# A change to a kernel

A Trainium2 kernel in raw Bass. Each change is traced through the code before it is run; then its result is given, and at the end why.

## The inputs

From the reference program:

~~~python
kernel_name = 'mk_adj_preln_d4_adj_r2_be23f4'
~~~

The reference program's inputs, by name, type and shape:

~~~text
x: float32 [16, 512, 384]
adj: bool [16, 512, 512]
L0_gnn_W: float32 [12, 384, 32]
L0_gnn_b: float32 [32]
L0_gnn_w_src: float32 [12, 32, 1]
L0_gnn_w_dst: float32 [12, 32, 1]
L0_gnn_H_w: float32 [384, 384]
L0_gnn_H_b: float32 [384]
L1_gnn_Wq: float32 [384, 384]
L1_gnn_bq: float32 [384]
L1_gnn_Wk: float32 [384, 384]
L1_gnn_bk: float32 [384]
L1_gnn_Wv: float32 [384, 384]
L1_gnn_bv: float32 [384]
L1_gnn_Wf: float32 [384, 384]
L1_gnn_bf: float32 [384]
L2_gnn_W: float32 [12, 384, 32]
L2_gnn_b: float32 [32]
L2_gnn_w_src: float32 [12, 32, 1]
L2_gnn_w_dst: float32 [12, 32, 1]
L2_gnn_H_w: float32 [384, 384]
L2_gnn_H_b: float32 [384]
L3_gnn_W: float32 [12, 384, 32]
L3_gnn_b: float32 [32]
L3_gnn_w_src: float32 [12, 32, 1]
L3_gnn_w_dst: float32 [12, 32, 1]
L3_gnn_H_w: float32 [384, 384]
L3_gnn_H_b: float32 [384]
~~~

## The kernel

This version passes the check below. Parts that the changes do not touch are left out, as marked.

~~~python
from contextlib import ExitStack
import concourse.bass as bass
from concourse import mybir
F32 = mybir.dt.float32
F32R = mybir.dt.float32r
BF16 = mybir.dt.bfloat16
U8 = mybir.dt.uint8
ALU = mybir.AluOpType
ACT = mybir.ActivationFunctionType
AX_X = mybir.AxisListType.X
P = 128
B = 16
N = 512
D = 384
NT = N // P
KC = D // P
H = 12
E = D // H
PAIRS = H // 2
MH = 6
MD = D // MH
EPS = 1e-5
NEG = -9000000000000000.0
Q0, Q1, Q2, Q3 = 0, 32, 64, 96
TASKS = 16
T_HNT, T_H = 0, 3
T_HT = (7, 9, 10)
T_Z = (8, 12, 13, 15)
T_SD, T_COL = 11, 14
SLOT_TASKS = ((0, 1, 2), (3, 4), (5, 6), (7, 8, 9, 10), (11, 12), (13, 14, 15))
UNITS = MH * NT
MPAIRS = MH // 2
MTASKS = (("hT", 0), ("hT", 1), ("hT", 2), ("q", 0), ("v", 0), ("k", 0), ("v", 1), ("q", 1), ("v", 2),
          ("k", 1), ("v", 3), ("q", 2), ("k", 2))
MT = len(MTASKS)
SPLIT = tuple(n for n, (kind, c) in enumerate(MTASKS) if kind in "qk")
TASK_AT = {10: 0, 11: 1, 12: 2, 13: 3, 14: 4, 16: 5, 17: 6, 19: 7, 21: 8, 22: 9}
LATE_AT = {0: 10, 1: 11, 3: 12}
AT_STATS = 5
TURN = 3
AT_PV = 9 + TURN
OUT_AT = {6: 0, 7: 1, 8: 2, 10: 3}
CUT = 11
def program(nc, x, adj, adj_t, gat_w, gat_bias, gat_ws, wq, wk, wv, wf, mha_bias, mha_bf, out, passes=("g0", "m", "g2")):
    ctx = ExitStack()
    with ctx:
        def sb(name, shape, dt=F32):
            return ctx.enter_context(nc.sbuf_tensor(name, shape, dt))
        def sem(name):
            return ctx.enter_context(nc.semaphore(name))
        xin = sb("xin", [P, 2, NT, D])
# ... lines 52 to 55 left out
        with nc.sbuf_tensor("gate", [P, 2, NT, D], F32) as gate:
            pass
        q_parts = sb("q_parts", [P, MH, N], F32R)
        with nc.sbuf_tensor("vals", [P, 2, NT, H, 64], F32) as vals:
# ... lines 60 to 69 left out
        ex = sb("ex", [P, NT, D])
# ... lines 71 to 74 left out
        maskb = sb("maskb", [P, 2, NT, N], U8)
        wcat = sb("wcat", [P, KC, 2 * D])
        wcol = sb("wcol", [P, KC, 2])
        wsd = sb("wsd", [P, KC, 64])
        wts_row = wts[0:1, :, :, :, :].rearrange("p r a t n -> p (r a t n)")
        biasf = wts_row[:, 0:6 * D].rearrange("p (k d) -> p k d", k=3)
# ... lines 81 to 84 left out
        ident = sb("ident", [P, P])
        sel = sb("sel", [P, H, P], F32R)
        st6 = sb("st6", [P, NT, 6])
        mv = sb("mv", [P, NT, 2])
# ... lines 89 to 91 left out
        rstd = sb("rstd", [P, NT])
        nmr = sb("nmr", [P, NT])
        dm = sb("dm", [P, 4])
        mwf = sb("mwf", [P, KC, D])
        negm = sb("negm", [P, 2, NT, N])
        mbias = sb("mbias", [P, 3, KC])
        nmax = sb("nmax", [P, 3])
        rsum = sb("rsum", [P, 3])
        rinv = sb("rinv", [P, 3])
        mwq, mwk = wcat[:, :, 0:D], wcat[:, :, D:2 * D]
        mwv = hb[:, 0:KC, :]
        mv_tile = skip
        probT = wts
        ctxT = thT
        scores = o1[:, 0, :, :].rearrange("p t d -> p (t d)").rearrange("p (r n) -> p r n", r=3)
        expd = ex[:, :, :].rearrange("p t d -> p (t d)").rearrange("p (r n) -> p r n", r=3)
        probs = hn1[:, :, :].rearrange("p t d -> p (t d)").rearrange("p (r n) -> p r n", r=3)
        banks = [ctx.enter_context(nc.psum_tensor(f"bank{i}", [P, 512], F32))[:, :] for i in range(8)]
        vbc, acc, back, ring = banks[0:4], banks[4], banks[5], banks[6:8]
        s_ps, pt_ps, ctx_ps, mring, out_ps = banks[0:2], banks[2:4], banks[4], banks[5:7], banks[7]
        x_in = [sem("x_in0"), sem("x_in1")]
        mask_in = [sem("mask_in0"), sem("mask_in1")]
        stored = sem("stored")
        w_in = sem("w_in")
        const_step = sem("const_step")
        waits_met = {e.engine: sem(n + "_waits_met") for n, e in (("dve", nc.vector), ("pool", nc.gpsimd), ("sp", nc.sync))}
        const_done = sem("const_done")
        wprep_pool = sem("wprep_pool")
        pool_const = sem("pool_const")
        bias_step = sem("bias_step")
        bias_done = sem("bias_done")
        bn_stats_done = sem("bn_stats_done")
        bn_aggr_done = sem("bn_aggr_done")
        var_ready = sem("var_ready")
        rstd_ready = sem("rstd_ready")
        nmr_ready = sem("nmr_ready")
        hn_ready = sem("hn_ready")
        xh_done = sem("xh_done")
        hn_used = sem("hn_used")
        gate_half = sem("gate_half")
        gate_prod = sem("gate_prod")
        gate_scaled = sem("gate_scaled")
        skip_ready = sem("skip_ready")
        task_done = sem("task_done")
        task_free = sem("task_free")
        dmax_done = sem("dmax_done")
        dmax_scaled = sem("dmax_scaled")
        dmax_ready = sem("dmax_ready")
        relu_sd = sem("relu_sd")
        rows_ready = sem("rows_ready")
        vhi_ready = sem("vhi_ready")
        vlo_ready = sem("vlo_ready")
        vals_ready = sem("vals_ready")
        vbc_done = sem("vbc_done")
        wts_ready = sem("wts_ready")
        acc_done = sem("acc_done")
        acc_free = sem("acc_free")
        back_done = sem("back_done")
        rcp_done = sem("rcp_done")
        o1_ready = sem("o1_ready")
        exp_done = sem("exp_done")
        elu_done = sem("elu_done")
        gated = sem("gated")
        res_ready = sem("res_ready")
        m_w_in = sem("m_w_in")
# ... lines 157 to 181 left out
        block = ctx.enter_context(nc.Block())
        def nodes(ap):
            return ap.rearrange("(t p) d -> p t d", p=P)
        def met(eng):
            eng.sem_inc(waits_met[eng.engine], 1)
        def earlier_pass(eng, graphs):
            if not isinstance(graphs, int) or graphs > 0:
                eng.wait_ge(stored, graphs * 16 + 1)
        def walk(eng, gat, mha):
            n = 0
            if "g0" in passes:
                gat(0, 0, x, 0)
                n += B
            if "m" in passes:
                mha(out if n else x, n)
                n += B
            if "g2" in passes:
                with eng.Fori(0, 2) as l:
                    gat(l * B + B, l + 1, out, n - B)
# ... lines 201 to 227 left out
            for p in range(3, PAIRS):
                slot(base + B - 2, 0, p, True, 1)
            for p in range(PAIRS):
                slot(base + B - 1, 1, p, True, 0)
            drain(base + B - 1, 1)
        @block.sync
        def _(sp):
            sp.sem_inc(stored, 1)
            def load_mask(s, src):
                sp.dma_start(maskb[:, s], src.rearrange("(t p) n -> p t n", p=P)).then_inc(mask_in[s], 16)
            def gat(base, layer, src, off):
                earlier_pass(sp, base + off)
                sp.dma_start(wcat[:, :, :], gat_w[layer].rearrange("(c p) n -> p c n", p=P)).then_inc(w_in, 16)
                sp.dma_start(wcol[:, :, :], gat_ws[layer].rearrange("(c p) s -> p c s", p=P)).then_inc(w_in, 16)
                sp.dma_start(biasf[:, 0, :], gat_bias[layer]).then_inc(w_in, 16)
                sp.dma_start(nb1[:, :], gat_bias[layer, 0, 0:P].rearrange("(p o) -> p o", o=1)).then_inc(w_in, 16)
                for s in range(2):
                    sp.dma_start(xin[:, s], nodes(src[s])).then_inc(x_in[s], 16)
                    load_mask(s, adj_t[s])
                def turn(i, k, s, more):
                    if more:
                        sp.wait_ge(skip_ready, i + 1)
                        met(sp)
                        sp.dma_start(xin[:, s], nodes(src[k + 2])).then_inc(x_in[s], 16)
                        sp.wait_ge(wts_ready, i * H + H)
                        met(sp)
                        load_mask(s, adj_t[k + 2])
                    sp.wait_ge(res_ready, i + 2)
                    met(sp)
                    sp.dma_start(nodes(out[k]), res[:, :, :]).then_inc(stored, 16)
                with sp.Fori(0, B // 2 - 1) as j:
                    for s in range(2):
                        turn(base + j * 2 + s, j * 2 + s, s, True)
                for s in range(2):
                    turn(base + B - 2 + s, B - 2 + s, s, False)
            def mha(src, before):
                earlier_pass(sp, before)
                for tile, w in ((mwq, wq), (mwk, wk), (mwv, wv), (mwf[:, :, :], wf)):
# ... lines 266 to 268 left out
                for s in range(2):
                    sp.dma_start(xin[:, s], nodes(src[s])).then_inc(x_in[s], 16)
                    load_mask(s, adj[s])
                sp.dma_start(res[:, :, :], nodes(src[0])).then_inc(m_x_in, 16)
                def turn(i, s, more):
                    if more:
                        sp.wait_ge(m_hn_ready, i + 1)
                        met(sp)
                        sp.dma_start(xin[:, s], nodes(src[i + 2])).then_inc(x_in[s], 16)
                        sp.wait_ge(m_negm_ready, i + 1)
                        met(sp)
                        load_mask(s, adj[i + 2])
                    sp.wait_ge(m_out_read, i * NT + NT + 1)
                    met(sp)
                    sp.dma_start(nodes(out[i]), res[:, :, :]).then_inc(stored, 16)
                def next_x(i):
                    sp.wait_ge(stored, (i + before) * 16 + 17)
                    met(sp)
                    sp.dma_start(res[:, :, :], nodes(src[i + 1])).then_inc(m_x_in, 16)
                with sp.Fori(0, B // 2 - 1) as j:
                    for s in range(2):
                        turn(j * 2 + s, s, True)
                        next_x(j * 2 + s)
                turn(B - 2, 0, False)
                next_x(B - 2)
                turn(B - 1, 1, False)
            walk(sp, gat, mha)
            total = {"g0": B, "g2": 2 * B, "m": B}
            sp.wait_ge(stored, 16 * sum(total[q] for q in passes) + 1)
        @block.tensor
        def _(pe):
            pe.wait_ge(const_done, 1)
            pe.sem_inc(back_done, 1)
            pe.sem_inc(m_pv_done, 1)
            pe.sem_inc(m_out_done, 1)
            def task(i, s, k):
                bank = ring[k % 2]
                if not (isinstance(i, int) and i == 0 and k < 2):
                    pe.wait_ge(task_free, i * TASKS + k - 1)
                if k < T_H:
                    if k == 0:
                        pe.wait_ge(hn_ready, i + 1)
                    for t in range(NT):
                        last = nc.tensor.transpose(bank[:, t * P:(t + 1) * P], hn[:, t, k * P:(k + 1) * P], ident[:, :])
                elif k < T_HT[0] or k in T_Z:
                    is_h = k < T_HT[0]
                    t = k - T_H if is_h else T_Z.index(k)
                    cols = slice(0, D) if is_h else slice(D, 2 * D)
                    if k == T_H:
                        pe.wait_ge(task_free, i * TASKS + T_H)
                    nc.tensor.matmul(bank[:, 0:D], onesb[:, :], brow[:, cols], start=True, stop=False)
                    for c in range(KC):
                        last = nc.tensor.matmul(bank[:, 0:D], hnT[:, c, t * P:(t + 1) * P], wcat[:, c, cols],
                                                start=False, stop=c == KC - 1)
                elif k in T_HT:
                    c = T_HT.index(k)
                    if c == 0:
                        pe.wait_ge(task_free, i * TASKS + k)
                    for t in range(NT):
                        last = nc.tensor.transpose(bank[:, t * P:(t + 1) * P], hb[:, t, c * P:(c + 1) * P], ident[:, :])
                elif k == T_SD:
                    pe.wait_ge(task_free, i * TASKS + T_SD)
                    for c in range(KC):
                        last = nc.tensor.matmul(bank[0:64, :], wsd[:, c, :], thT[:, c, :], start=c == 0, stop=c == KC - 1)
                else:
                    pe.wait_ge(rows_ready, i + 1)
                    for t in range(NT):
                        last = nc.tensor.transpose(bank[:, t * P:(t + 1) * P], rows[:, t * P:(t + 1) * P], ident[:, :])
                last.then_inc(task_done, 1)
            def broadcast_v(i, s, a):
                if a == 0:
                    pe.wait_ge(vlo_ready, i + 1)
                if not (isinstance(i, int) and i == 0 and a < 4):
                    pe.wait_ge(wts_ready, i * H + a - 3)
                nc.tensor.matmul(vbc[a % 4][:, :], sel[:, a, :], vparts[:, s, :], start=True, stop=True).then_inc(vbc_done, 1)
            def weighted_sums(i, s, p):
                pe.wait_ge(vals_ready, i + 1)
                pe.wait_ge(wts_ready, i * H + 2 * p + 2)
                if not (isinstance(i, int) and i == 0 and p < 1):
                    pe.wait_ge(acc_free, i * PAIRS + p + 1)
                for t in range(NT):
                    for a in range(2):
                        last = nc.tensor.matmul(acc[64 * a:64 * a + 64, :], vals[:, s, t, 2 * p + a, :],
                                                wts[:, p % 2, a, t, :], start=t == 0, stop=t == NT - 1,
                                                tile_position=(0, 64 * a))
                last.then_inc(acc_done, 1)
            def turn_back(i, p):
                pe.wait_ge(acc_free, i * PAIRS + p + 2)
                if not (isinstance(i, int) and i == 0 and p < 1):
                    pe.wait_ge(o1_ready, i * PAIRS + p + 1)
                for t in range(NT):
                    last = nc.tensor.transpose(back[:, t * P:(t + 1) * P], accT[:, p % 2, t * P:(t + 1) * P], ident[:, :])
                last.then_inc(back_done, 1)
            def gat(base, layer, src, off):
                pe.wait_ge(w_in, 64 * (layer + 1))
                pe.wait_ge(wprep_pool, layer + 1)
                pe.wait_ge(bias_done, layer + 1)
                def pre(i, s):
                    for k in range(TASKS):
                        task(i, s, k)
                    broadcast_v(i, s, 0)
                    broadcast_v(i, s, 1)
                def slot(i, s, p, prev, nxt):
                    if p >= 1:
                        weighted_sums(i, s, p - 1)
                    elif prev:
                        weighted_sums(i - 1, 1 - s, PAIRS - 1)
                    if p < PAIRS - 1:
                        broadcast_v(i, s, 2 * p + 2)
                        broadcast_v(i, s, 2 * p + 3)
                    for n, k in enumerate(SLOT_TASKS[p]):
                        if nxt:
                            task(i + 1, 1 - s, k)
                        if n == 0 and p >= 1:
                            turn_back(i, p - 1)
                        elif n == 0 and prev:
                            turn_back(i - 1, PAIRS - 1)
                    if p == PAIRS - 1 and nxt:
                        broadcast_v(i + 1, 1 - s, 0)
                        broadcast_v(i + 1, 1 - s, 1)
                def drain(i, s):
                    weighted_sums(i, s, PAIRS - 1)
                    turn_back(i, PAIRS - 1)
                gat_slots(pe, base, pre, slot, drain)
            def mha(src, before):
                pe.wait_ge(m_w_in, 16 * 6)
                pe.wait_ge(m_bias_done, 1)
                def mtask(i, s, n):
# ... lines 397 to 413 left out
                    else:
                        w = mwq if kind == "q" else mwk
                        if n == SPLIT[0]:
                            pe.wait_ge(m_task_free, i * MT + KC)
                        for k in range(KC):
                            last = nc.tensor.matmul(bank[:, :], w[:, k, c * P:(c + 1) * P], hnT[:, k, :],
                                                    start=k == 0, stop=k == KC - 1)
                    last.then_inc(m_task_done, 1)
                def score(i, u):
                    h, t = u // NT, u % NT
                    if u % 8 == 0:
                        pe.wait_ge(m_split, i * len(SPLIT) + 2 * (h // 2) + 2)
                        pe.wait_ge(m_k_doubled, i * MPAIRS + h // 2 + 1)
                    if not (isinstance(i, int) and i == 0 and u < 2):
                        pe.wait_ge(m_masked, i * UNITS + u - 1)
                    for part in range(2):
                        last = nc.tensor.matmul(s_ps[u % 2][:, :], q_parts[:, h, t * P:(t + 1) * P], k_parts[:, part, h, :],
                                                start=part == 0, stop=part == 1)
                    last.then_inc(m_score_done, 1)
                def turn_probs(i, u):
                    pe.wait_ge(m_prob_ready, i * UNITS + u + 1)
                    if not (isinstance(i, int) and i == 0 and u < 2):
                        pe.wait_ge(m_probT_ready, i * UNITS + u - 1)
                    for k in range(NT):
                        last = nc.tensor.transpose(pt_ps[u % 2][:, k * P:(k + 1) * P], probs[:, u % 3, k * P:(k + 1) * P], ident[:, :])
                    last.then_inc(m_turned, 1)
# ... lines 440 to 451 left out
                def project(i, t):
                    if t == 0:
                        pe.wait_ge(m_ctx_ready, i * MPAIRS + MPAIRS + 1)
                    pe.wait_ge(m_out_read, i * NT + t + 1)
                    nc.tensor.matmul(out_ps[:, 0:D], onesb[:, :], brow[:, 0:D], start=True, stop=False)
                    for c in range(KC):
                        last = nc.tensor.matmul(out_ps[:, 0:D], ctxT[:, c, t * P:(t + 1) * P], mwf[:, c, :],
                                                start=False, stop=c == KC - 1)
                    last.then_inc(m_out_done, 1)
                def pre(i, s):
                    for n in range(MT):
                        mtask(i, s, n)
                    score(i, 0)
# ... lines 465 to 483 left out
                def drain(i, s):
                    for u in range(UNITS - TURN, UNITS):
                        turn_probs(i, u)
                    context(i, s, 2)
                    for t in range(NT):
                        project(i, t)
                mha_units(pe, pre, at, drain)
            walk(pe, gat, mha)
        @block.scalar
        def _(act):
            act.sem_inc(acc_free, 1)
            act.sem_inc(m_ctx_ready, 1)
            act.wait_ge(const_done, 1)
            def normalize(i, s):
                act.wait_ge(nmr_ready, i + 1)
                act.wait_ge(hn_used, i) if not (isinstance(i, int) and i == 0) else None
                for t in range(NT):
                    last = nc.scalar.activation(hn[:, t, :], xin[:, s, t, :], ACT.Relu, bias=nmr[:, t:t + 1], scale=rstd[:, t:t + 1])
                last.then_inc(hn_ready, 1)
            def empty(i, s, k):
                bank = ring[k % 2]
                act.wait_ge(task_done, i * TASKS + k + 1)
                if k < T_H:
                    last = nc.scalar.activation(hnT[:, k, :], bank[:, :], ACT.Copy)
                elif k < T_HT[0]:
                    if k == T_H and not (isinstance(i, int) and i == 0):
                        act.wait_ge(vals_ready, i)
                    last = nc.scalar.activation(hb[:, k - T_H, :], bank[:, 0:D], ACT.Copy)
                elif k in T_Z:
                    if k == T_Z[0] and not (isinstance(i, int) and i == 0):
                        act.wait_ge(res_ready, i)
                    last = nc.scalar.activation(gate[:, s, T_Z.index(k), :], bank[:, 0:D], ACT.Tanh, scale=0.5)
                elif k in T_HT:
                    last = nc.scalar.activation(thT[:, T_HT.index(k), :], bank[:, :], ACT.Tanh, bias=nb1[:, :])
                elif k == T_SD:
                    act.wait_ge(dmax_ready, i + 1)
                    nc.scalar.activation(rows[Q1:Q1 + H, :], bank[Q1:Q1 + H, :], ACT.Exp, bias=dm[Q1:Q1 + H, 1:2], scale=0.8)
                    nc.scalar.activation(rows[Q2:Q2 + H, :], bank[Q1:Q1 + H, :], ACT.Exp, bias=dm[Q1:Q1 + H, 2:3], scale=0.2)
                    last = nc.scalar.activation(rr[0:H, :], bank[0:H, :], ACT.Relu, bias=dm[0:H, 0:1])
                else:
                    nc.scalar.activation(ucol[:, s, :, :], bank.rearrange("p (t c) -> p t c", t=NT)[:, :, Q1:Q1 + H], ACT.Copy)
                    nc.scalar.activation(dcol[:, :, :], bank.rearrange("p (t c) -> p t c", t=NT)[:, :, Q2:Q2 + H], ACT.Copy)
                    last = nc.scalar.activation(vals[:, s, :, :, E], bank.rearrange("p (t c) -> p t c", t=NT)[:, :, Q2:Q2 + H], ACT.Copy)
                last.then_inc(task_free, 1)
                if k == T_SD:
                    act.wait_ge(task_free, i * TASKS + T_SD + 1)
                    nc.scalar.activation(rows[0:H, :], rr[0:H, :], ACT.Exp, scale=-0.8).then_inc(rows_ready, 1)
                    act.wait_ge(rows_ready, i + 1)
                    nc.scalar.activation(vparts[0:H, s, :], rows[0:H, :], ACT.Copy).then_inc(vhi_ready, 1)
            def copy_acc(i, p):
                act.wait_ge(acc_done, i * PAIRS + p + 1)
                if not (isinstance(i, int) and i == 0 and p < 2):
                    act.wait_ge(back_done, i * PAIRS + p)
                nc.scalar.activation(accT[:, p % 2, :], acc[:, :], ACT.Copy).then_inc(acc_free, 1)
            def exps(i, s):
                act.wait_ge(o1_ready, i * PAIRS + PAIRS + 1)
                if not (isinstance(i, int) and i == 0):
                    act.wait_ge(res_ready, i + 1)
                nc.scalar.activation(ex[:, :, :], o1[:, s, :, :], ACT.Exp, bias=minus1[:, :]).then_inc(exp_done, 1)
            def gat(base, layer, src, off):
                act.wait_ge(bias_done, layer + 1)
                def pre(i, s):
                    normalize(i, s)
                    for k in range(TASKS):
                        empty(i, s, k)
                    normalize(i + 1, 1 - s)
                def slot(i, s, p, prev, nxt):
                    if p == 2 and prev:
                        exps(i - 1, 1 - s)
                    if p >= 1:
                        copy_acc(i, p - 1)
                    elif prev:
                        copy_acc(i - 1, PAIRS - 1)
                    if nxt:
                        for k in SLOT_TASKS[p]:
                            empty(i + 1, 1 - s, k)
                    if nxt == 2 and p == 5:
                        normalize(i + 2, s)
                def drain(i, s):
                    copy_acc(i, PAIRS - 1)
                    exps(i, s)
                gat_slots(act, base, pre, slot, drain)
            def mha(src, before):
                act.wait_ge(m_bias_done, 1)
                def normalize(i, s, tiles=range(NT)):
                    act.wait_ge(m_nmr_ready, i + 1)
                    for t in tiles:
                        last = nc.scalar.activation(hn[:, t, :], xin[:, s, t, :], ACT.Relu, bias=nmr[:, t:t + 1], scale=rstd[:, t:t + 1])
                    if tiles[-1] == NT - 1:
                        last.then_inc(m_hn_ready, 1)
                def empty(i, s, n):
                    kind, c = MTASKS[n]
                    bank = mring[n % 2]
                    act.wait_ge(m_task_done, i * MT + n + 1)
                    if kind == "hT":
                        last = nc.scalar.activation(hnT[:, c, :], bank[:, :], ACT.Copy)
                    elif kind == "v":
                        last = nc.scalar.activation(mv_tile[:, s, c, :], bank[:, 0:D], ACT.Copy)
                    else:
                        for a in range(2):
                            own = slice(64 * a, 64 * a + 64)
                            if kind == "q":
                                last = nc.scalar.activation(q_parts[own, 2 * c + a, :], bank[own, :], ACT.Identity,
                                                            bias=mbias[own, 0, c:c + 1])
                            else:
                                for to in (slice(0, 64), slice(64, P)):
                                    last = nc.scalar.activation(k_parts[to, 0, 2 * c + a, :], bank[own, :], ACT.Identity,
                                                                bias=mbias[own, 1, c:c + 1])
                    last.then_inc(m_task_free, 1)
                def double_low(i, n):
                    c = MTASKS[n][1]
                    act.wait_ge(m_split, i * len(SPLIT) + SPLIT.index(n) + 1)
                    for a in range(2):
                        own, other = slice(64 * a, 64 * a + 64), slice(64 * (1 - a), 64 * (1 - a) + 64)
                        last = nc.scalar.activation(k_parts[other, 1, 2 * c + a, :],
                                                    k_parts[own, 1, 2 * c + a, :].bitcast(F32), ACT.Copy)
                    last.then_inc(m_k_doubled, 1)
                def exp(i, u):
                    act.wait_ge(m_masked, i * UNITS + u + 1)
                    if not (isinstance(i, int) and i == 0 and u < 3):
                        act.wait_ge(m_prob_ready, i * UNITS + u - 2)
                    r = u % 3
                    nc.scalar.activation(expd[:, r, :], scores[:, r, :], ACT.Exp, bias=nmax[:, r:r + 1], scale=-1.0,
                                         accum_out=rsum[:, r:r + 1]).then_inc(m_exp_done, 1)
                def copy_ctx(i, q):
                    act.wait_ge(m_pv_done, i * MPAIRS + q + 2)
                    if q == 0:
                        act.wait_ge(m_out_done, i * NT + 1)
                    nc.scalar.activation(ctxT[:, q, :], ctx_ps[:, :], ACT.Identity, bias=mbias[:, 2, q:q + 1]).then_inc(m_ctx_ready, 1)
                def pre(i, s):
                    normalize(i, s)
                    for n in range(MT):
                        empty(i, s, n)
                        if MTASKS[n][0] == "k":
                            double_low(i, n)
                def at(i, s, u, prev, nxt):
# ... lines 620 to 638 left out
                    elif prev and u == AT_PV + 16 - UNITS:
                        copy_ctx(i - 1, 2)
                mha_units(act, pre, at, lambda i, s: copy_ctx(i, 2))
            walk(act, gat, mha)
        @block.vector
        def _(dve):
# ... lines 645 to 656 left out
            def ln_stats(s, loads, n, stats_done, aggr_done, var_done):
                dve.wait_ge(x_in[s], loads)
                for t in range(NT):
                    last = nc.vector.bn_stats(st6[:, t, :], xin[:, s, t, :])
                last.then_inc(stats_done, 1)
                dve.wait_ge(stats_done, n)
                met(dve)
                for t in range(NT):
                    last = nc.vector.bn_aggr(mv[:, t, :], st6[:, t, :])
                last.then_inc(aggr_done, 1)
                dve.wait_ge(aggr_done, n)
                nc.vector.tensor_scalar(veps[:, :], mv[:, :, 1], EPS, None, ALU.add).then_inc(var_done, 1)
            def bias_rows(layer):
                n = [layer * 6]
                def link(ins):
                    n[0] = n[0] + 1
                    ins.then_inc(bias_step, 1)
                    dve.wait_ge(bias_step, n[0])
                dve.wait_ge(w_in, 64 * (layer + 1))
                nc.vector.memset(vals[:, :, :, :, :], 0.0)
                nc.vector.tensor_scalar(nb1[:, :], nb1[:, :], -1.0, -1.0, ALU.mult, ALU.add)
                link(nc.vector.tensor_scalar(biasf[:, 0, 0:D], biasf[:, 0, 0:D], 1.0, None, ALU.add))
                link(nc.vector.tensor_copy(brow[0:1, :], biasf[:, 0, :]))
                link(nc.vector.tensor_tensor(biasf[:, 1, :], biasf[:, 0, :], brow[0:1, :], ALU.subtract))
                link(nc.vector.tensor_copy(biasp[:, 0, :], biasf[:, 1, :]))
                link(nc.vector.tensor_tensor(biasf[:, 2, :], biasf[:, 1, :], biasp[:, 0, :], ALU.subtract))
                link(nc.vector.tensor_copy(brow[Q1:Q1 + 1, :], biasp[:, 0, :]))
                nc.vector.tensor_copy(brow[Q2:Q2 + 1, :], biasf[:, 2, :]).then_inc(bias_done, 1)
            def neg_mean(i):
                dve.wait_ge(rstd_ready, i + 1)
                nc.vector.scalar_tensor_tensor(out=nmr[:, :], in0=mv[:, :, 0], scalar=-1.0, in1=rstd[:, :],
                                               op0=ALU.mult, op1=ALU.mult).then_inc(nmr_ready, 1)
            def dmax(i):
                sd = ring[T_SD % 2]
                dve.wait_ge(task_done, i * TASKS + T_SD + 1)
                nc.vector.tensor_reduce(dm[Q1:Q1 + H, 0:1], sd[Q1:Q1 + H, :], AX_X, ALU.max).then_inc(dmax_done, 1)
                dve.wait_ge(dmax_done, i + 1)
                nc.vector.tensor_scalar(dm[Q1:Q1 + H, 1:2], dm[Q1:Q1 + H, 0:1], -0.8, None, ALU.mult)
                nc.vector.tensor_scalar(dm[Q1:Q1 + H, 2:3], dm[Q1:Q1 + H, 0:1], -0.2, None, ALU.mult)
                nc.vector.tensor_copy(dm[0:H, 0:1], dm[Q1:Q1 + H, 0:1]).then_inc(dmax_ready, 1)
            def v_low(i, s):
                dve.wait_ge(vhi_ready, i + 1)
                nc.vector.tensor_tensor(vparts[Q1:Q1 + H, s, :], rows[0:H, :], vparts[0:H, s, :].bitcast(F32),
                                        ALU.subtract).then_inc(vlo_ready, 1)
            def values(i, s):
                dve.wait_ge(task_free, i * TASKS + T_COL + 1)
                nc.vector.tensor_tensor(vals[:, s, :, :, 0:E], hb[:, :, :].rearrange("p t (a e) -> p t a e", e=E),
                                        dcol[:, :, :].unsqueeze(3).to_broadcast([P, NT, H, E]),
                                        ALU.mult).then_inc(vals_ready, 1)
            def weights(i, s, a):
                dve.wait_ge(vbc_done, i * H + a + 1)
                if a % 2 == 0 and not (isinstance(i, int) and i == 0 and a < 4):
                    dve.wait_ge(acc_done, i * PAIRS + a // 2 - 1)
                for t in range(NT):
                    last = nc.vector.scalar_tensor_tensor(out=wts[:, a // 2 % 2, a % 2, t, :], in0=vbc[a % 4][:, :],
                                                          scalar=ucol[:, s, t, a:a + 1], in1=maskb[:, s, t, :],
                                                          op0=ALU.max, op1=ALU.mult)
                last.then_inc(wts_ready, 1)
            def divide(i, s, p):
                g = i * PAIRS + p + 1
                b4 = back.rearrange("p (t a c) -> p t a c", t=NT, a=2)
                dve.wait_ge(back_done, g + 1)
                nc.vector.reciprocal(rcp[:, :, :], b4[:, :, :, E]).then_inc(rcp_done, 1)
                dve.wait_ge(rcp_done, g)
                nc.vector.tensor_tensor(o1[:, s, :, 2 * p * E:(2 * p + 2) * E].rearrange("p t (a e) -> p t a e", e=E),
                                        b4[:, :, :, 0:E], rcp[:, :, :].unsqueeze(3).to_broadcast([P, NT, 2, E]),
                                        ALU.mult).then_inc(o1_ready, 1)
            def finish(i, s, off):
                dve.wait_ge(exp_done, i + 1)
                nc.vector.scalar_tensor_tensor(out=ex[:, :, :], in0=ex[:, :, :], scalar=1.0, in1=o1[:, s, :, :],
                                               op0=ALU.min, op1=ALU.max).then_inc(elu_done, 1)
                dve.wait_ge(elu_done, i + 1)
                dve.wait_ge(skip_ready, i + 1)
                nc.vector.tensor_tensor(ex[:, :, :], ex[:, :, :], gate[:, s, :, :], ALU.mult).then_inc(gated, 1)
                dve.wait_ge(gated, i + 1)
                dve.wait_ge(stored, (i + off) * 16 + 1)
                nc.vector.tensor_tensor(res[:, :, :], ex[:, :, :], skip[:, s, :, :], ALU.add).then_inc(res_ready, 1)
            def gat(base, layer, src, off):
                bias_rows(layer)
                def nth(i, s):
                    return 8 * (i + off - s) + 16
                def pre(i, s):
                    dve.wait_ge(mask_in[s], nth(i, s))
                    stats(i, s)
                    neg_mean(i)
                    dmax(i)
                    v_low(i, s)
                    values(i, s)
                    stats(i + 1, 1 - s)
                    neg_mean(i + 1)
                def stats(i, s):
                    ln_stats(s, nth(i, s), i + 1, bn_stats_done, bn_aggr_done, var_ready)
                def slot(i, s, p, prev, nxt):
                    if p == 0 and prev:
                        dve.wait_ge(mask_in[s], nth(i, s))
                    weights(i, s, 2 * p)
                    if p >= 2:
                        divide(i, s, p - 2)
                    elif prev:
                        divide(i - 1, 1 - s, PAIRS + p - 2)
                    if p == 4 and nxt == 2:
                        stats(i + 2, s)
                    if p == 5 and nxt == 2:
                        neg_mean(i + 2)
                    if p == 5 and nxt:
                        v_low(i + 1, 1 - s)
                    weights(i, s, 2 * p + 1)
                    if p == 4 and nxt:
                        dmax(i + 1)
                    if p == 2 and prev:
                        finish(i - 1, 1 - s, off)
                    if p == 5 and nxt:
                        values(i + 1, 1 - s)
                def drain(i, s):
                    divide(i, s, PAIRS - 2)
                    divide(i, s, PAIRS - 1)
                    finish(i, s, off)
                gat_slots(dve, base, pre, slot, drain)
            def mha(src, before):
                dve.wait_ge(m_w_in, 16 * 6)
                made = [0]
                def link(ins):
                    made[0] += 1
                    ins.then_inc(m_bias_step, 1)
                    dve.wait_ge(m_bias_step, made[0])
# ... lines 782 to 788 left out
                nc.vector.tensor_copy(brow[Q2:Q2 + 1, 0:D], biasf[:, 2, 0:D]).then_inc(m_bias_done, 1)
                def stats(i, s):
                    ln_stats(s, 8 * (i + before - s) + 16, i + 1, m_stats_done, m_aggr_done, m_var_ready)
                def neg_mean(i):
                    dve.wait_ge(m_rstd_ready, i + 1)
                    nc.vector.scalar_tensor_tensor(out=nmr[:, :], in0=mv[:, :, 0], scalar=-1.0, in1=rstd[:, :],
                                                   op0=ALU.mult, op1=ALU.mult).then_inc(m_nmr_ready, 1)
# ... lines 796 to 812 left out
                def masked(i, s, u):
                    if u == 0:
                        dve.wait_ge(m_negm_ready, i + 1)
                    dve.wait_ge(m_score_done, i * UNITS + u + 1)
                    if not (isinstance(i, int) and i == 0 and u < 3):
                        dve.wait_ge(m_exp_done, i * UNITS + u - 2)
                    met(dve)
                    r = u % 3
                    nc.vector.tensor_tensor_reduce(out=scores[:, r, :], in0=s_ps[u % 2][:, :], in1=negm[:, s, u % NT, :],
                                                   scale=-1.0, scalar=3e38, op0=ALU.add, op1=ALU.min,
                                                   accum_out=nmax[:, r:r + 1]).then_inc(m_masked, 1)
                def invert(i, u):
                    dve.wait_ge(m_exp_done, i * UNITS + u + 1)
                    if not (isinstance(i, int) and i == 0 and u < 3):
                        dve.wait_ge(m_prob_ready, i * UNITS + u - 2)
                    nc.vector.reciprocal(rinv[:, u % 3:u % 3 + 1], rsum[:, u % 3:u % 3 + 1]).then_inc(m_rinv_ready, 1)
                def copy_probT(i, s, u):
                    h, t = u // NT, u % NT
                    q = h // 2
                    dve.wait_ge(m_turned, i * UNITS + u + 1)
                    if u % 8 == 0 and not (isinstance(i, int) and i == 0 and q < 2):
                        dve.wait_ge(m_pv_done, i * MPAIRS + q)
                    nc.vector.tensor_copy(probT[:, (s + q) % 2, h % 2, :, t * P:(t + 1) * P],
                                          pt_ps[u % 2].rearrange("p (k n) -> p k n", k=NT)).then_inc(m_probT_ready, 1)
                def residual(i, t):
                    dve.wait_ge(m_out_done, i * NT + t + 2)
                    if t == 0:
                        dve.wait_ge(m_x_in, i * 16 + 16)
                    nc.vector.tensor_tensor(res[:, t, :], out_ps[:, 0:D], res[:, t, :], ALU.add).then_inc(m_out_read, 1)
                def pre(i, s):
                    dve.wait_ge(mask_in[s], 8 * (i + before - s) + 16)
                    stats(i, s)
                    neg_mean(i)
                    for n in SPLIT:
                        split(i, n)
                def at(i, s, u, prev, nxt):
# ... lines 849 to 865 left out
                    if nxt and u == AT_STATS:
                        stats(i + 1, 1 - s)
                    if nxt and u == AT_STATS + 1:
                        neg_mean(i + 1)
                def drain(i, s):
                    invert(i, UNITS - 1)
                    for u in range(UNITS - TURN - 1, UNITS):
                        copy_probT(i, s, u)
                    for t in range(NT):
                        residual(i, t)
                mha_units(dve, pre, at, drain)
            walk(dve, gat, mha)
        @block.gpsimd
        def _(pool):
            made = [0]
            def link(ins):
                made[0] += 1
                ins.then_inc(pool_const, 1)
                pool.wait_ge(pool_const, made[0])
            selF = ex[:, :, :].rearrange("p t (a c) -> p (t a) c", c=P)
            link(nc.gpsimd.memset(ident[:, :], 0.0))
            link(nc.gpsimd.memset(selF, 0.0))
            link(nc.gpsimd.memset(wsd[:, :, :], 0.0))
            link(nc.gpsimd.memset(mhalf[:, :], -0.5))
            link(nc.gpsimd.affine_select(out=ident[:, :], in_=ident[:, :], compare_op=ALU.not_equal, fill=1.0,
                                         base=0, pattern=[[-1, P]], channel_multiplier=1))
            for q in (Q0, Q1):
                link(nc.gpsimd.affine_select(out=selF, in_=selF, compare_op=ALU.not_equal, fill=1.0, base=-q,
                                             pattern=[[-1, H], [0, P]], channel_multiplier=1))
            link(nc.gpsimd.tensor_copy(sel[:, :, :], selF))
            pool.wait_ge(const_step, 2)
            pool.sem_inc(const_done, 1)
            def rsqrt(i):
                pool.wait_ge(var_ready, i + 1)
                nc.gpsimd.tensor_tensor(rstd[:, :], veps[:, :], mhalf[:, :], ALU.pow).then_inc(rstd_ready, 1)
            def skip_early(i, s):
                pool.wait_ge(hn_ready, i + 1)
                if not (isinstance(i, int) and i == 0):
                    pool.wait_ge(res_ready, i)
                nc.gpsimd.tensor_tensor(skip[:, s, :, :], xin[:, s, :, :], hn[:, :, :], ALU.add).then_inc(xh_done, 1)
                if not (isinstance(i, int) and i == 0):
                    pool.wait_ge(skip_ready, i)
                    met(pool)
                nc.gpsimd.tensor_scalar(hn1[:, :, :], hn[:, :, :], 1.0, 1.0, ALU.add, ALU.mult).then_inc(hn_used, 1)
            def skip_late(i, s):
                pool.wait_ge(task_free, i * TASKS + T_Z[-1] + 1)
                pool.wait_ge(hn_used, i + 1)
                met(pool)
                nc.gpsimd.tensor_scalar(gate[:, s, :, :], gate[:, s, :, :], 0.5, 0.5, ALU.mult, ALU.add).then_inc(gate_half, 1)
                pool.wait_ge(gate_half, i + 1)
                nc.gpsimd.tensor_tensor(hn1[:, :, :], hn1[:, :, :], gate[:, s, :, :], ALU.mult).then_inc(gate_prod, 1)
                pool.wait_ge(gate_prod, i + 1)
                pool.wait_ge(xh_done, i + 1)
                nc.gpsimd.tensor_tensor(skip[:, s, :, :], skip[:, s, :, :], hn1[:, :, :], ALU.subtract).then_inc(skip_ready, 1)
            def gat(base, layer, src, off):
                pool.wait_ge(w_in, 64 * (layer + 1))
                met(pool)
                for c in range(KC):
                    for j in range(4):
                        a = 4 * c + j
                        last = nc.gpsimd.tensor_copy(wsd[32 * j:32 * j + 32, c, a:a + 33:32], wcol[32 * j:32 * j + 32, c, :])
                last.then_inc(wprep_pool, 1)
                pool.wait_ge(wprep_pool, layer + 1)
                def pre(i, s):
                    rsqrt(i)
                    skip_early(i, s)
                    rsqrt(i + 1)
                def slot(i, s, p, prev, nxt):
                    if p == 4 and nxt == 2:
                        rsqrt(i + 2)
                    if p == 0:
                        skip_late(i, s)
                    if p == 1 and nxt:
                        skip_early(i + 1, 1 - s)
                gat_slots(pool, base, pre, slot, lambda i, s: None)
            def mha(src, before):
                pool.wait_ge(m_w_in, 16 * 6)
                def rsqrt(i):
                    pool.wait_ge(m_var_ready, i + 1)
                    nc.gpsimd.tensor_tensor(rstd[:, :], veps[:, :], mhalf[:, :], ALU.pow).then_inc(m_rstd_ready, 1)
                def mask(i, s):
                    pool.wait_ge(mask_in[s], 8 * (i + before - s) + 16)
                    met(pool)
                    nc.gpsimd.tensor_scalar(negm[:, s, :, :], maskb[:, s, :, :], -1.0, -NEG, ALU.add, ALU.mult).then_inc(m_negm_ready, 1)
                def scale(i, u):
                    r = u % 3
                    pool.wait_ge(m_rinv_ready, i * UNITS + u + 1)
                    if not (isinstance(i, int) and i == 0 and u < 3):
                        pool.wait_ge(m_turned, i * UNITS + u - 2)
                    met(pool)
                    nc.gpsimd.tensor_scalar(probs[:, r, :], expd[:, r, :], rinv[:, r:r + 1], 1.0, ALU.mult, ALU.mult).then_inc(m_prob_ready, 1)
                def pre(i, s):
                    mask(i, s)
                    rsqrt(i)
                def at(i, s, u, prev, nxt):
                    if u >= 1:
                        scale(i, u - 1)
                    elif prev:
                        scale(i - 1, UNITS - 1)
                    if nxt and u == AT_STATS:
                        rsqrt(i + 1)
                    if nxt and u == AT_PV + 1:
                        mask(i + 1, 1 - s)
                mha_units(pool, pre, at, lambda i, s: scale(i, UNITS - 1))
            walk(pool, gat, mha)
def layout(inputs):
    import numpy as np
    def a(name):
        return np.asarray(inputs[name])
    gat = ("L0_gnn_", "L2_gnn_", "L3_gnn_")
    adj = a("adj")
    return {
# ... lines 978 to 981 left out
        "gat_bias": np.stack([np.concatenate([np.tile(a(g + "b"), H), a(g + "H_b")])[None] for g in gat]),
# ... lines 983 to 987 left out
def kernel(**inputs):
    import numpy as np
    import concourse.bacc as bacc
    from concourse import mybir as mb
    from concourse.bass_utils import run_bass_kernel_spmd
    arrays = layout(inputs)
    nc = bacc.Bacc("TRN2", target_bir_lowering=False, num_devices=1)
    aps = [nc.dram_tensor(n, v.shape, mb.dt.from_np(v.dtype), kind="ExternalInput").ap() for n, v in arrays.items()]
    out = nc.dram_tensor("out", (B, N, D), mb.dt.float32, kind="ExternalOutput").ap()
    program(nc, *aps, out)
    r = run_bass_kernel_spmd(nc, [arrays], core_ids=[0])
    return np.asarray(r.results[0]["out"])
~~~

## The check

Each version is built for the chip and then run in the instruction-level simulator with its race detector on. The run must end, and the outputs must be finite and agree with the reference within bounds. A version can fail by a data race, a semaphore race, a deadlock, NaN or inf, wrong values, a read of memory that it has not written, or a refusal by the build. The simulator fills memory that was never written with NaN and refuses most reads of bytes that still belong to an earlier tile.

## Change 1, to the kernel above

~~~diff
--- before.py
+++ after.py
@@ -106,6 +106,7 @@
         scores = o1[:, 0, :, :].rearrange("p t d -> p (t d)").rearrange("p (r n) -> p r n", r=3)
         expd = ex[:, :, :].rearrange("p t d -> p (t d)").rearrange("p (r n) -> p r n", r=3)
         probs = hn1[:, :, :].rearrange("p t d -> p (t d)").rearrange("p (r n) -> p r n", r=3)
+        selF = ex[:, :, :].rearrange("p t (a c) -> p (t a) c", c=P)
         banks = [ctx.enter_context(nc.psum_tensor(f"bank{i}", [P, 512], F32))[:, :] for i in range(8)]
         vbc, acc, back, ring = banks[0:4], banks[4], banks[5], banks[6:8]
         s_ps, pt_ps, ctx_ps, mring, out_ps = banks[0:2], banks[2:4], banks[4], banks[5:7], banks[7]
@@ -116,6 +117,7 @@
         const_step = sem("const_step")
         waits_met = {e.engine: sem(n + "_waits_met") for n, e in (("dve", nc.vector), ("pool", nc.gpsimd), ("sp", nc.sync))}
         const_done = sem("const_done")
+        sel_ready = sem("sel_ready")
         wprep_pool = sem("wprep_pool")
         pool_const = sem("pool_const")
         bias_step = sem("bias_step")
@@ -141,6 +143,7 @@
         rows_ready = sem("rows_ready")
         vhi_ready = sem("vhi_ready")
         vlo_ready = sem("vlo_ready")
+        vals_cleared = sem("vals_cleared")
         vals_ready = sem("vals_ready")
         vbc_done = sem("vbc_done")
         wts_ready = sem("wts_ready")
@@ -237,13 +240,14 @@
                 sp.dma_start(maskb[:, s], src.rearrange("(t p) n -> p t n", p=P)).then_inc(mask_in[s], 16)
             def gat(base, layer, src, off):
                 earlier_pass(sp, base + off)
+                sp.dma_start(xin[:, 0], nodes(src[0])).then_inc(x_in[0], 16)
                 sp.dma_start(wcat[:, :, :], gat_w[layer].rearrange("(c p) n -> p c n", p=P)).then_inc(w_in, 16)
                 sp.dma_start(wcol[:, :, :], gat_ws[layer].rearrange("(c p) s -> p c s", p=P)).then_inc(w_in, 16)
                 sp.dma_start(biasf[:, 0, :], gat_bias[layer]).then_inc(w_in, 16)
                 sp.dma_start(nb1[:, :], gat_bias[layer, 0, 0:P].rearrange("(p o) -> p o", o=1)).then_inc(w_in, 16)
-                for s in range(2):
-                    sp.dma_start(xin[:, s], nodes(src[s])).then_inc(x_in[s], 16)
-                    load_mask(s, adj_t[s])
+                load_mask(0, adj_t[0])
+                sp.dma_start(xin[:, 1], nodes(src[1])).then_inc(x_in[1], 16)
+                load_mask(1, adj_t[1])
                 def turn(i, k, s, more):
                     if more:
                         sp.wait_ge(skip_ready, i + 1)
@@ -298,6 +302,7 @@
         @block.tensor
         def _(pe):
             pe.wait_ge(const_done, 1)
+            pe.wait_ge(sel_ready, 1)
             pe.sem_inc(back_done, 1)
             pe.sem_inc(m_pv_done, 1)
             pe.sem_inc(m_out_done, 1)
@@ -360,11 +365,13 @@
                     last = nc.tensor.transpose(back[:, t * P:(t + 1) * P], accT[:, p % 2, t * P:(t + 1) * P], ident[:, :])
                 last.then_inc(back_done, 1)
             def gat(base, layer, src, off):
-                pe.wait_ge(w_in, 64 * (layer + 1))
-                pe.wait_ge(wprep_pool, layer + 1)
-                pe.wait_ge(bias_done, layer + 1)
                 def pre(i, s):
                     for k in range(TASKS):
+                        if k == T_H:
+                            pe.wait_ge(w_in, 64 * (layer + 1))
+                            pe.wait_ge(bias_done, layer + 1)
+                        if k == T_SD:
+                            pe.wait_ge(wprep_pool, layer + 1)
                         task(i, s, k)
                     broadcast_v(i, s, 0)
                     broadcast_v(i, s, 1)
@@ -494,6 +501,7 @@
             act.sem_inc(acc_free, 1)
             act.sem_inc(m_ctx_ready, 1)
             act.wait_ge(const_done, 1)
+            nc.scalar.activation(sel[:, :, :], selF, ACT.Copy).then_inc(sel_ready, 1)
             def normalize(i, s):
                 act.wait_ge(nmr_ready, i + 1)
                 act.wait_ge(hn_used, i) if not (isinstance(i, int) and i == 0) else None
@@ -541,12 +549,15 @@
                     act.wait_ge(res_ready, i + 1)
                 nc.scalar.activation(ex[:, :, :], o1[:, s, :, :], ACT.Exp, bias=minus1[:, :]).then_inc(exp_done, 1)
             def gat(base, layer, src, off):
-                act.wait_ge(bias_done, layer + 1)
                 def pre(i, s):
                     normalize(i, s)
                     for k in range(TASKS):
+                        if k == T_HT[0]:
+                            act.wait_ge(bias_done, layer + 1)
+                        if k == T_SD:
+                            normalize(i + 1, 1 - s)
+                            act.wait_ge(vals_cleared, layer + 1)
                         empty(i, s, k)
-                    normalize(i + 1, 1 - s)
                 def slot(i, s, p, prev, nxt):
                     if p == 2 and prev:
                         exps(i - 1, 1 - s)
@@ -673,7 +684,6 @@
                     ins.then_inc(bias_step, 1)
                     dve.wait_ge(bias_step, n[0])
                 dve.wait_ge(w_in, 64 * (layer + 1))
-                nc.vector.memset(vals[:, :, :, :, :], 0.0)
                 nc.vector.tensor_scalar(nb1[:, :], nb1[:, :], -1.0, -1.0, ALU.mult, ALU.add)
                 link(nc.vector.tensor_scalar(biasf[:, 0, 0:D], biasf[:, 0, 0:D], 1.0, None, ALU.add))
                 link(nc.vector.tensor_copy(brow[0:1, :], biasf[:, 0, :]))
@@ -732,18 +742,18 @@
                 dve.wait_ge(stored, (i + off) * 16 + 1)
                 nc.vector.tensor_tensor(res[:, :, :], ex[:, :, :], skip[:, s, :, :], ALU.add).then_inc(res_ready, 1)
             def gat(base, layer, src, off):
-                bias_rows(layer)
                 def nth(i, s):
                     return 8 * (i + off - s) + 16
                 def pre(i, s):
-                    dve.wait_ge(mask_in[s], nth(i, s))
                     stats(i, s)
                     neg_mean(i)
+                    bias_rows(layer)
+                    stats(i + 1, 1 - s)
+                    neg_mean(i + 1)
+                    dve.wait_ge(mask_in[s], nth(i, s))
                     dmax(i)
                     v_low(i, s)
                     values(i, s)
-                    stats(i + 1, 1 - s)
-                    neg_mean(i + 1)
                 def stats(i, s):
                     ln_stats(s, nth(i, s), i + 1, bn_stats_done, bn_aggr_done, var_ready)
                 def slot(i, s, p, prev, nxt):
@@ -882,7 +892,6 @@
                 made[0] += 1
                 ins.then_inc(pool_const, 1)
                 pool.wait_ge(pool_const, made[0])
-            selF = ex[:, :, :].rearrange("p t (a c) -> p (t a) c", c=P)
             link(nc.gpsimd.memset(ident[:, :], 0.0))
             link(nc.gpsimd.memset(selF, 0.0))
             link(nc.gpsimd.memset(wsd[:, :, :], 0.0))
@@ -892,7 +901,6 @@
             for q in (Q0, Q1):
                 link(nc.gpsimd.affine_select(out=selF, in_=selF, compare_op=ALU.not_equal, fill=1.0, base=-q,
                                              pattern=[[-1, H], [0, P]], channel_multiplier=1))
-            link(nc.gpsimd.tensor_copy(sel[:, :, :], selF))
             pool.wait_ge(const_step, 2)
             pool.sem_inc(const_done, 1)
             def rsqrt(i):
@@ -918,18 +926,20 @@
                 pool.wait_ge(xh_done, i + 1)
                 nc.gpsimd.tensor_tensor(skip[:, s, :, :], skip[:, s, :, :], hn1[:, :, :], ALU.subtract).then_inc(skip_ready, 1)
             def gat(base, layer, src, off):
-                pool.wait_ge(w_in, 64 * (layer + 1))
-                met(pool)
-                for c in range(KC):
-                    for j in range(4):
-                        a = 4 * c + j
-                        last = nc.gpsimd.tensor_copy(wsd[32 * j:32 * j + 32, c, a:a + 33:32], wcol[32 * j:32 * j + 32, c, :])
-                last.then_inc(wprep_pool, 1)
-                pool.wait_ge(wprep_pool, layer + 1)
                 def pre(i, s):
                     rsqrt(i)
+                    pool.wait_ge(rstd_ready, i + 1)
+                    pool.wait_ge(w_in, 64 * (layer + 1))
+                    met(pool)
+                    for c in range(KC):
+                        for j in range(4):
+                            a = 4 * c + j
+                            last = nc.gpsimd.tensor_copy(wsd[32 * j:32 * j + 32, c, a:a + 33:32], wcol[32 * j:32 * j + 32, c, :])
+                    last.then_inc(wprep_pool, 1)
+                    pool.wait_ge(wprep_pool, layer + 1)
+                    rsqrt(i + 1)
                     skip_early(i, s)
-                    rsqrt(i + 1)
+                    nc.gpsimd.memset(vals[:, :, :, :, :], 0.0).then_inc(vals_cleared, 1)
                 def slot(i, s, p, prev, nxt):
                     if p == 4 and nxt == 2:
                         rsqrt(i + 2)
~~~

### Trace

1. The hunks, in order:
- `selF`, a view of `ex`, moves up to program scope.
- New semaphores `sel_ready` and `vals_cleared`.
- Sync `gat`: `xin[:, 0]` loads before the four weight DMAs, then mask 0, `xin[:, 1]`, mask 1. Touches `x_in`, `w_in`, `mask_in`.
- PE prologue: adds a wait on `sel_ready`.
- PE `gat`: the waits on `w_in` and `bias_done` move to `k == T_H` (3), that on `wprep_pool` to `k == T_SD` (11).
- ACT prologue: copies `selF` to `sel`.
- ACT `gat`: the `bias_done` wait moves to `T_HT[0]` (7); `normalize(i + 1, 1 - s)` and a `vals_cleared` wait now come before `empty` of task 11.
- DVE `bias_rows`: loses the memset of `vals`.
- DVE `gat`: `bias_rows` follows `neg_mean(i)`; `stats(i + 1)` and `neg_mean(i + 1)` move ahead of the mask wait and `dmax(i)`. Touches `st6`, `mv`, `veps`, `nmr`.
- Pool prologue: loses the `selF` definition and the `sel` copy.
- Pool `gat`: weight preparation goes between `rsqrt(i)` and `rsqrt(i + 1)`; `skip_early(i)` now follows `rsqrt(i + 1)`; the memset of `vals` comes last. Touches `rstd`, `wsd`, `vals`.

2. `sel`. Pool builds `selF` through `link`, each step waiting on `pool_const`, then `pool.sem_inc(const_done, 1)`. ACT waits `const_done` and runs `nc.scalar.activation(sel[:, :, :], selF, ACT.Copy).then_inc(sel_ready, 1)`. PE waits `sel_ready` before any task, so the first `sel[:, a, :]` read is ordered. The operands are SBUF, fp32 in and F32R out, an output kind ACT already writes in `q_parts` style copies. The next write of `ex` is `exps` on ACT (or `expd`, also ACT), and that needs PE work, which is behind `sel_ready`. Closed.

3. Sync order. `earlier_pass` still precedes every load. `w_in` still receives 4 × 16 = 64 per layer and every waiter asks for the full 64. `x_in[0]` and `x_in[1]` get one load each before the turns. Moving `xin[:, 0]` forward changes no count.

4. PE's moved waits. Tasks 0 to 2 read `hn` and `ident`: the first has `hn_ready`, the second `const_done`. Task 3 reads `onesb`, `brow` and `wcat`: `bias_done` and `w_in` are waited just before it. Task 11 reads `wsd` after `wprep_pool`. Task 7's emptying on ACT reads `nb1` after `bias_done`. All first uses remain behind their waits.

5. `vals`. Is the clear ordered before the writers? Pool memset increments `vals_cleared`; ACT waits `layer + 1` before task 11, so its write of `vals[:, s, :, :, E]` at task 14 follows. DVE `values` waits `task_free, i * TASKS + T_COL + 1`, which ACT gives after that. Old readers of a previous layer are behind `stored`, hence behind `x_in`, `hn_ready` and the Pool's memset. Aliases in lines 60 to 69 are left out and not judged. The printed chain holds.

6. Deadlock in `pre` with i = 0. ACT before task 11 needs `nmr_ready` 2, `hn_used` 1 and `vals_cleared` 1. DVE gives `nmr_ready` 2 after `bias_rows`, which waits only on `w_in` and its own steps, and `rstd_ready` 2. Pool gives that after `var_ready` 2 and weight preparation. Then `skip_early(0)` needs `hn_ready` 1, which ACT gave first. DVE `dmax(0)` waits `task_done` 12; PE gets there through `task_free` 11, met by tasks 0 to 10, and ACT's task 11 waits `dmax_ready` 1. No cycle.

7. `hn`. `normalize(1)` overwrites `hn` before task 11. PE's readers, tasks 0 to 2, have been emptied by ACT, which waited `task_done`. Pool's readers are covered by `hn_used`. The next readers, PE's task 0 of graph 1 and Pool's `skip_early(1)`, wait `hn_ready` 2. Closed.

8. The single-buffered statistics. `rstd = sb("rstd", [P, NT])` and `nmr = sb("nmr", [P, NT])` carry no index by s. ACT's `normalize(0)` reads both in four activations (`bias=nmr[:, t:t + 1], scale=rstd[:, t:t + 1]`), and only the last increments `hn_ready`. Do the second writes wait for it?

Pool, i = 0: `rsqrt(0)` writes `rstd`; `wait_ge(rstd_ready, 1)`; `wait_ge(w_in, 64)`; twelve copies; `wait_ge(wprep_pool, 1)`; `rsqrt(1)`, which waits `var_ready` 2 and writes `rstd` again. `skip_early(0)`, with `pool.wait_ge(hn_ready, i + 1)`, comes only after it.

In the earlier order `rsqrt(1)` stood behind that `hn_ready` wait, so it followed `normalize(0)`. The swap removes the wait from its path.

9. Could another wait supply that order? `var_ready` 2 comes from DVE `stats(1)`, reached after `neg_mean(0)` (`rstd_ready` 1) and `bias_rows` (`w_in`, `bias_step`). `stats(1)` waits `x_in[1]`, `bn_stats_done` and `bn_aggr_done`. `x_in[1]` comes from a DMA in the sync prologue with no wait beyond `earlier_pass`. None of these increments is made by ACT after `normalize(0)`. So Pool's second `rstd` write and ACT's first reads are unordered. The Trainium skill says engines have their own streams and synchronise only through semaphores, so text position gives nothing here.

10. `nmr` likewise. DVE's `neg_mean(1)` waits only `rstd_ready` 2 and then writes `nmr`. Previously `dmax(0)` with `task_done` 12 came first, which implied that `hn` had been made and transposed. Now `dmax` comes after, and that implied order is gone as well. Timing may let `normalize(0)` finish early while the weights load, but neither write waits for a semaphore that records it, and at values of 2 or more the hazard repeats in layers 1 and 2.

11. `mv`, `st6` and `veps`: `neg_mean(0)` reads `mv` earlier on DVE than `stats(1)`, and a `bias_rows` chain of waited steps lies between. `veps` is read by Pool `rsqrt(0)`, and `neg_mean(0)` waits its `rstd_ready` 1 before `stats(1)` writes it. Those hold.

12. Weighing. Steps 2 to 7 find no hang, missing first write or illegal operand. Steps 8 to 10 find two pairs of accesses with no order: ACT's reads of `rstd` and `nmr` for graph 0 against Pool's and DVE's writes for graph 1, in the first `pre`. A race detector should report this before any value is compared. The forecast is a data race. The remaining doubt is a detector that only counts accesses overlapping in time.

Verdict before the run: it fails with a data race (chance of passing: 8 in 100).

### Result

The version failed with a data race.

~~~text
RaceCondition: Single-core race (core 0)
WRITE(rstd) without proper synchronization with prior op READ(rstd) which is Activation instruction #2, but this WRITE is only synchronized with Activation instructions through #0.
Prior Instruction I-4184 : ACT Activation wait:S[nmr_ready]>=1 out=[dt.float32@hn_set:[[1536, 128], [1, 384]]] in=[dt.float32@xin_set:[[3072, 128], [1, 384]], dt.float32@nmr_set:[[4, 128], [1, 1]], dt.float32@rstd_set:[[4, 128], [1, 1]], 0] func=ActivationFunctionType.Relu 
Current Instruction I-8670 :  PL TensorTensor wait:S[var_ready]>=2 out=[dt.float32@rstd_set:[[4, 128], [1, 4]]] in=[dt.float32@veps_set:[[4, 128], [1, 4]], dt.float32@mhalf_set:[[4, 128], [1, 4]]] op=AluOpType.pow  update:S[rstd_ready]++1
~~~

## Trying a fix

Step 8 found this. In the message, I-8670 is Pool's `rsqrt(1)`, waiting `var_ready` >= 2 and writing `rstd`; I-4184, Activation #2, is a `normalize(0)` read behind `nmr_ready` >= 1. Pool's order reaches only #0. Waiting `hn_ready` covers that read and step 10's `nmr`.

~~~diff
--- before.py
+++ after.py
@@ -938,4 +938,5 @@
                     last.then_inc(wprep_pool, 1)
                     pool.wait_ge(wprep_pool, layer + 1)
+                    pool.wait_ge(hn_ready, i + 1)
                     rsqrt(i + 1)
                     skip_early(i, s)
~~~

The fourth activation of `normalize(i)` gives `hn_ready`, so the second `rstd` write follows all four reads. `neg_mean(i + 1)` waits for that write's `rstd_ready`, which also orders `nmr`. `normalize(i)` needs only the first `nmr_ready`, so no cycle arises, and no count changes. The remaining risk is an alias in the left-out lines, such as that of `biasp`, now that `bias_rows` overlaps the first tasks. Chance of passing: 83 in 100.

The patched version passed the check.

The pass confirms that the added wait removes the reported race and that nothing hidden behind it fails; the patched version was not run on a chip. It cures the fault. `rsqrt(i + 1)` in `pre` may no longer overlap `normalize(i)`, but `skip_early(i, s)` right behind it needed that wait anyway, and the rest of the change stays. In layers 1 and 2 `normalize(i)` also waits for `hn_used` at `i`, which `skip_early` of the earlier graphs has already given, so the added wait makes no cycle there either. The forecast's worry about `biasp` was a guess at left-out lines; no failure showed.

## Why change 1 failed

A second write of a single-buffered tile must be ordered after every read of its first value. Before the change, `pool.wait_ge(hn_ready, i + 1)` inside `skip_early(i, s)` stood ahead of `rsqrt(i + 1)` and gave that order.

The Trainium skill's architecture page says engines run in parallel and synchronise only through semaphores, and calls unsynchronised access to the same memory a real hazard. A chip could therefore normalise part of graph 0 with graph 1's `rstd`. This was not run on a chip.

The trace in hindsight. The forecast before the run was right. Steps 8 and 9 decided it: they name the `rstd` pair and find no ACT increment after `normalize(0)` on Pool's path. Step 10's `nmr` pair is likely a second race of the failing version, not reported; the patched version lacks it, because `rstd_ready` 2 there follows `hn_ready` 1. Step 5 left the aliases in lines 60 to 69 unjudged; the patched version's pass settles that doubt for the simulator. Step 12's doubt about the detector is settled: it reports missing order.

To carry over. When a producer for the next item is moved ahead of a consumer for the current one, list the waits it used to follow and check whether one of them guarded a single-buffered tile such as `rstd` against its earlier readers.
